# A change to a kernel

A Trainium2 kernel in raw Bass. Each change is traced through the code before it is run; then its result is given, and at the end why.

## The inputs

From the reference program:

~~~python
kernel_name = 'mk_adj_ffn_d1_adj_r2_a705f4'
~~~

The reference program's inputs, by name, type and shape:

~~~text
x: float32 [8, 1024, 128]
adj: int32 [8, 1024, 1024]
L0_gnn_weight: float32 [3, 128, 128]
L0_gnn_w_ih: float32 [384, 128]
L0_gnn_w_hh: float32 [384, 128]
L0_gnn_b_ih: float32 [384]
L0_gnn_b_hh: float32 [384]
L0_ffn_Wg: float32 [128, 8]
L0_ffn_bg: float32 [8]
L0_ffn_W1: float32 [8, 128, 256]
L0_ffn_b1: float32 [8, 256]
L0_ffn_W2: float32 [8, 256, 128]
L0_ffn_b2: float32 [8, 128]
~~~

## The kernel

This version passes the check below. Parts that the changes do not touch are left out, as marked.

~~~python
import concourse.bass as bass
from concourse import mybir
from contextlib import ExitStack
F32 = mybir.dt.float32
R32 = mybir.dt.float32r
I32 = mybir.dt.int32
U32 = mybir.dt.uint32
BF16 = mybir.dt.bfloat16
ALU = mybir.AluOpType
ACT = mybir.ActivationFunctionType
P = 128
B = 8
N = 1024
T = N // P
LAYERS = 3
CH = 512
CT = CH // P
EPS = 1e-5
STG = 4
def f32(ap):
    return ap.bitcast(F32)
def need(eng, sem, value):
    if isinstance(value, int) and value <= 0:
        return
    eng.wait_ge(sem, value)
E = 8
HC = 2
J = E * HC
TOP = 2
ROUNDS = 2
GB = B // ROUNDS
REG = GB * N + CH
NT = GB * N * TOP // CH + E
SPARE = E * REG
RS = SPARE + NT * CH
def gnn_ffn(nc, x, adj, weight, w_ih, w_hh, b_ih, b_hh, Wg, bg, W1, b1, W2, b2, out):
    with ExitStack() as whole:
        def sb(name, shape, dt=F32):
            return whole.enter_context(nc.sbuf_tensor(name, shape, dt))
        def sem(name):
            return whole.enter_context(nc.semaphore(name))
        bank = [whole.enter_context(nc.psum_tensor(f"bank{i}", [P, CH], F32)) for i in range(8)]
        x2 = sb("x2", [P, B * T, P])
        ident = sb("ident", [P, P])
        sorted_x = nc.dram_tensor("sorted_x", (ROUNDS * RS, P), F32, kind="Internal").ap()
        sorted_y = [nc.dram_tensor(f"sorted_y{r}", (NT * CH, P), F32, kind="Internal").ap() for r in range(ROUNDS)]
# ... lines 47 to 50 left out
def graphs(nc, x, adj, weight, w_ih, w_hh, b_ih, b_hh, Wg, bg, bank, x2, ident, sorted_x, slots, counts, sem):
    with ExitStack() as ctx:
        def sb(name, shape, dt=F32):
            return ctx.enter_context(nc.sbuf_tensor(name, shape, dt))
        AG = bank[0:2]
        R, Z, HN, IN = bank[2:6]
        TR = bank[6:8]
        stage = sb("stage", [P, STG, N], I32)
        A = [sb(f"A{i}", [P, T, N], R32) for i in range(2)]
# ... lines 60 to 69 left out
        xn = sb("xn", [P, T, P])
        stats = sb("stats", [P, T, 6])
        mv = sb("mv", [P, T, 2])
        veps = sb("veps", [P, T])
        rstd = sb("rstd", [P, T])
        r_st = sb("r_st", [P, T, 6])
        r_m = sb("r_m", [P, T, 2])
        r_ve = sb("r_ve", [P, T])
        r_rs = sb("r_rs", [P, T])
        wi_hi = sb("wi_hi", [P, LAYERS, 3, P], R32)
        wi_lo = sb("wi_lo", [P, LAYERS, 3, P], R32)
        wh_hi = sb("wh_hi", [P, 3, P], R32)
        wh_lo = sb("wh_lo", [P, 3, P], R32)
# ... lines 83 to 85 left out
        xr = [sb(f"xr{i}", [P, T, P]) for i in range(2)]
# ... lines 87 to 96 left out
        before = sb("before", [P, E, E], BF16)
# ... lines 98 to 125 left out
        ln_stats = sem("ln_stats")
        ln_mv = sem("ln_mv")
        ln_veps = sem("ln_veps")
        ln_rstd = sem("ln_rstd")
        ln_xn = sem("ln_xn")
        prep_hi = sem("prep_hi")
        prep_lo = sem("prep_lo")
        prep_t = sem("prep_t")
        r_stats = sem("r_stats")
        r_mv = sem("r_mv")
        r_veps = sem("r_veps")
        r_rstd = sem("r_rstd")
        r_xr = sem("r_xr")
# ... lines 139 to 141 left out
        scattered = sem("scattered")
        bg_full = sem("bg_full")
        tr_full = sem("tr_full")
        tr_free = sem("tr_free")
# ... lines 146 to 148 left out
        ag_los = sem("ag_los")
# ... lines 150 to 163 left out
        def chunk_no(it, half, l, c):
            return 12 * it + 6 * half + 2 * l + c
        def tr_no(it, half, k):
            if is_first(it, half):
                return k if k < 4 else k - 2
            if is_last(it, half) and k >= 10:
                k -= 2
            return 24 * it + 12 * half - 4 + k
        LAST = 12 * B - 6
        def loop(eng, pair):
            pair(0)
            with eng.Fori(1, B // 2 - 1) as it:
                pair(it)
            pair(B // 2 - 1)
        def is_last(it, half):
            return half == 1 and isinstance(it, int) and it == B // 2 - 1
        def prev(it, half):
            return (it, 0) if half else (it - 1, 1)
        def routed(it, half):
            return not (isinstance(it, int) and it == 0)
        def is_first(it, half):
            return half == 0 and isinstance(it, int) and it == 0
        def hidden(l, what, half=None):
            return what[0] if l == 0 else what[1]
        block = ctx.enter_context(nc.Block())
        @block.sync
        def _(sp):
            av = adj.rearrange("b (t p) n -> b t p n", p=P)
            def rows(b, t, n):
                need(sp, a_made, n - STG + 1)
                sp.dma_start(stage[:, t % STG, :], av[b, t, :, :] if isinstance(b, int)
                             else av[bass.ds(b, 1), t, :, :].rearrange("o p n -> (o p) n")).then_inc(stage_in[t % STG], 16)
            for t in range(T):
                rows(0, t, t)
            sp.dma_start(x2[:, T:B * T, :], x.rearrange("b (t p) d -> p (b t) d", p=P)[:, T:B * T, :]).then_inc(x_in, 16)
            def pair(it):
                for half in range(2):
                    if not is_last(it, half):
                        nxt = 2 * it + half + 1
                        for t in range(T):
                            rows(nxt, t, 8 * nxt + t)
            loop(sp, pair)
        @block.gpsimd
        def _(pool):
            nc.gpsimd.memset(mhalf[:, :], -0.5).then_inc(id_made, 1)
            nc.gpsimd.memset(ident[:, :], 0.0).then_inc(id_made, 1)
            pool.wait_ge(id_made, 2)
            nc.gpsimd.affine_select(out=ident[:, :], in_=ident[:, :], compare_op=ALU.not_equal, fill=1.0,
                                    base=0, pattern=[[-1, P]], channel_multiplier=1).then_inc(id_made, 1)
            nc.gpsimd.memset(ones_row[:, :], 1.0).then_inc(id_made, 1)
            nc.gpsimd.memset(ones[:, :], 1.0).then_inc(id_made, 1)
            nc.gpsimd.memset(earlier[:, :], 1.0).then_inc(id_made, 1)
            nc.gpsimd.memset(before[:, :, :], 1.0).then_inc(id_made, 1)
            nc.gpsimd.memset(offset[:, T, :], 0.0).then_inc(id_made, 1)
            nc.gpsimd.memset(keep_count[:, :], 1.0).then_inc(id_made, 1)
            pool.wait_ge(id_made, 9)
            nc.gpsimd.affine_select(out=earlier[:, :], in_=earlier[:, :], compare_op=ALU.is_gt, fill=0.0,
                                    base=0, pattern=[[1, P]], channel_multiplier=-1).then_inc(id_made, 1)
# ... lines 222 to 228 left out
            ins.then_inc(id_made, 1)
            def result_scale(b):
                pool.wait_ge(r_veps, b + 1)
                nc.gpsimd.tensor_tensor(r_rs[:, :], r_ve[:, :], mhalf[:, :], ALU.pow).then_inc(r_rstd, 1)
            def scatter(b, half, first):
                pool.wait_ge(rows_made, b + 1)
                pool.sem_inc(pool_passed, 1)
                for t in range(first, first + 2):
                    for k in range(TOP):
                        nc.gpsimd.indirect_dma_start(
                            out=sorted_x, out_offset=bass.IndirectOffsetOnAxis(ap=rows_now[:, t, k:k + 1].bitcast(U32), axis=0),
                            in_=xr[half][:, t, :], in_offset=None).then_inc(scattered, 16)
            def input_scale(nb):
                pool.wait_ge(ln_veps, nb + 1)
                nc.gpsimd.tensor_tensor(rstd[:, :], veps[:, :], mhalf[:, :], ALU.pow).then_inc(ln_rstd, 1)
            def input_lo(nb):
                pool.wait_ge(prep_hi, nb + 1)
                need(pool, ag_full, 6 * (nb - 1) + 2)
                nc.gpsimd.tensor_tensor(hN_lo[0][:, :, :], xn[:, :, :], f32(hN_hi[0][:, :, :]),
                                        ALU.subtract).then_inc(prep_lo, 1)
            input_scale(0)
            input_lo(0)
            def keep(it, half, l, c):
                n = chunk_no(it, half, l, c)
                pool.wait_ge(z_done, n + 1)
                if l == 0:
                    pool.wait_ge(prep_t, 4 * (2 * it + half) + 4)
                else:
                    pool.wait_ge(h_done, n - 1)
                need(pool, h_done, n - 1)
                nc.gpsimd.tensor_tensor(zh[c][:, :], zt[c][:, :], hidden(l, hT)[:, c, :],
                                        ALU.mult).then_inc(zh_done, 1)
            def pair(it):
                for half in range(2):
                    more = not is_last(it, half)
                    nb = 2 * it + half + 1
                    for l in range(LAYERS):
                        for c in range(2):
                            keep(it, half, l, c)
                            if l == 0 and c == 0 and not is_first(it, half):
                                result_scale(2 * it + half - 1)
                            if l == 1 and c == 0 and more:
                                input_scale(nb)
                            if routed(it, half) and 1 <= 2 * l + c <= 4:
                                scatter(2 * it + half - 2, half, 2 * (2 * l + c - 1))
                        if l == 1 and more:
                            input_lo(nb)
            loop(pool, pair)
            result_scale(B - 1)
            for b in (B - 2, B - 1):
                for q in range(0, T, 2):
                    scatter(b, b % 2, q)
            pool.wait_ge(scattered, 16 * TOP * T * B)
        @block.scalar
        def _(act):
            act.dma_start(x2[:, 0:T, :], x.rearrange("b (t p) d -> b p t d", p=P)[0, :, :, :]).then_inc(x_in, 16)
            act.dma_start(w_raw, weight.rearrange("i d e -> d i e")).then_inc(w_loaded, 16)
            act.dma_start(wih_raw, w_ih.rearrange("(i j) e -> j i e", j=P)).then_inc(w_loaded, 16)
# ... lines 287 to 290 left out
            act.dma_start(bg_row[:, :], bg.rearrange("(o e) -> o e", o=1)).then_inc(w_loaded, 16)
            def input_hi(nb):
                act.wait_ge(ln_xn, nb + 1)
                need(act, ag_full, 6 * (nb - 1) + 2)
                nc.scalar.activation(hN_hi[0][:, :, :], xn[:, :, :], ACT.Copy).then_inc(prep_hi, 1)
            def input_turned(nb, c, tr, k):
                act.wait_ge(tr_full, tr + 1)
                need(act, zh_done, 6 * (nb - 1) + c + 1)
                need(act, hn_full, 6 * (nb - 1) + c + 1)
                nc.scalar.activation(hT[0][:, c, :], TR[k % 2][:, :], ACT.Copy).then_inc(prep_t, 1)
                nc.scalar.activation(hT_hi[0][:, c, :], TR[k % 2][:, :], ACT.Copy).then_inc(prep_t, 1)
            input_hi(0)
            for c in range(2):
                input_turned(0, c, c, c)
            def node_major_hi(it, half, l, c):
                n = chunk_no(it, half, l, c)
                k = {0: 2, 1: 6}[l] + c
                act.wait_ge(tr_full, tr_no(it, half, k) + 1)
                if c == 0:
                    act.wait_ge(ag_full, n + 2)
                nc.scalar.activation(hN_hi[1][:, CT * c:CT * c + CT, :], TR[k % 2][:, :].rearrange("p (t d) -> p t d", t=CT),
                                     ACT.Copy).then_inc(tok_hi, 1)
            def result_turned(b, c, tr):
                act.wait_ge(tr_full, tr + 1)
                need(act, gate, 7 * (b - 1) + 1)
                nc.scalar.activation(xrT[:, c, :], TR[c][:, :], ACT.Copy).then_inc(tr_free, 1)
            def pair(it):
                for half in range(2):
                    for l in range(LAYERS):
                        for c in range(2):
                            n = chunk_no(it, half, l, c)
                            act.wait_ge(ag_full, n + 1)
                            need(act, in_full, n - 1)
                            nc.scalar.activation(ag_hi[c][:, :], AG[c][:, :], ACT.Copy).then_inc(ag_his, 1)
                        if l == 2 and not is_last(it, half):
                            nb = 2 * it + half + 1
                            for c in range(2):
                                input_turned(nb, c, tr_no(it, half, 8 + c), 8 + c)
                        if l == 1 and not is_first(it, half):
                            for c in range(2):
                                result_turned(2 * it + half - 1, c, tr_no(it, half, 4 + c))
                        for c in range(2):
                            n = chunk_no(it, half, l, c)
                            act.wait_ge(r_full, n + 1)
                            need(act, h_done, n - 1)
                            if is_first(it, half) and l == 0:
                                act.wait_ge(w_split, 4)
                            nc.scalar.activation(rt[c][:, :], R[:, :], ACT.Sigmoid, bias=brz[:, 0:1]).then_inc(r_done, 1)
                            act.wait_ge(z_full, n + 1)
                            nc.scalar.activation(zt[c][:, :], Z[:, :], ACT.Sigmoid, bias=brz[:, 1:2]).then_inc(z_done, 1)
                            if c == 1 and l < 2:
                                node_major_hi(it, half, l, 0)
                            act.wait_ge(t2_done, n + 1)
                            nc.scalar.activation(rt[c][:, :], rt[c][:, :], ACT.Tanh, bias=bcol[:, 2:3]).then_inc(n_done, 1)
                        if l < 2:
                            node_major_hi(it, half, l, 1)
                        if l == 1 and not is_last(it, half):
                            input_hi(2 * it + half + 1)
            loop(act, pair)
            for c in range(2):
                result_turned(B - 1, c, LAST + 2 + c)
        @block.vector
        def _(dve):
            def tile(b, t, n=1):
                at = T * b + t
                v = x2[:, at:at + n, :] if isinstance(at, int) else x2[:, bass.ds(at, n), :]
                return v.rearrange("p o d -> p (o d)") if n == 1 else v
            def moments(b, st, m, ve, s_stats, s_mv, s_veps):
                dve.sem_inc(dve_passed, 1)
                for t in range(T):
                    ins = nc.vector.bn_stats(st[:, t, :], tile(b, t))
                ins.then_inc(s_stats, 1)
                dve.wait_ge(s_stats, b + 1)
                dve.sem_inc(dve_passed, 1)
                for t in range(T):
                    ins = nc.vector.bn_aggr(m[:, t, :], st[:, t, :])
                ins.then_inc(s_mv, 1)
                dve.wait_ge(s_mv, b + 1)
                nc.vector.tensor_scalar(ve[:, :], m[:, :, 1], EPS, None, ALU.add).then_inc(s_veps, 1)
            def normalise(b, dst, m, rs, done):
                for t in range(T):
                    ins = nc.vector.tensor_scalar(dst[:, t, :], tile(b, t), m[:, t, 0:1], rs[:, t:t + 1],
                                                  ALU.subtract, ALU.mult)
                ins.then_inc(done, 1)
            def input_norm(nb):
                dve.wait_ge(x_in, 16 if isinstance(nb, int) and nb == 0 else 32)
                moments(nb, stats, mv, veps, ln_stats, ln_mv, ln_veps)
            def input_apply(nb):
                dve.wait_ge(ln_rstd, nb + 1)
                need(dve, prep_lo, nb)
                need(dve, prep_t, 4 * nb)
                normalise(nb, xn, mv, rstd, ln_xn)
            def result_norm(b, tr):
                dve.wait_ge(tr_free, tr + 1)
                moments(b, r_st, r_m, r_ve, r_stats, r_mv, r_veps)
            def result_apply(b, half):
                dve.wait_ge(r_rstd, b + 1)
                need(dve, scattered, 16 * TOP * T * (b - 1))
                normalise(b, xr[half], r_m, r_rs, r_xr)
            def gates(b, tr):
                m = [7 * b]
                def then(ins):
                    m[0] = m[0] + 1
                    ins.then_inc(gate, 1)
                    dve.wait_ge(gate, m[0])
                dve.wait_ge(tr_full, tr + 1)
                ins = nc.vector.tensor_tensor(sc[:, :, :], TR[0][:, 0:T * E].rearrange("p (t e) -> p t e", t=T),
                                              bgb[:, :].rearrange("p (o e) -> p o e", o=1).to_broadcast([P, T, E]), ALU.add)
                ins.then_inc(tr_free, 1)
                dve.wait_ge(tr_free, tr + 1)
                mine = sc[:, :, :].rearrange("p t (i o) -> p t i o", o=1).to_broadcast([P, T, E, E])
                other = sc[:, :, :].rearrange("p t (o j) -> p t o j", o=1).to_broadcast([P, T, E, E])
                then(nc.vector.tensor_tensor(ties[:, :, :, :], other, mine, ALU.is_equal))
                then(nc.vector.tensor_tensor(beats[:, :, :, :], other, mine, ALU.is_gt))
                lower = before[:, :, :].rearrange("p (o i) j -> p o (i j)", o=1).to_broadcast([P, T, E * E])
                flat = ties[:, :, :, :].rearrange("p t i j -> p t (i j)")
                then(nc.vector.tensor_tensor(flat, flat, lower, ALU.mult))
                then(nc.vector.tensor_tensor(beats[:, :, :, :], beats[:, :, :, :], ties[:, :, :, :], ALU.add))
                then(nc.vector.tensor_reduce(rank[:, :, :], beats[:, :, :, :], mybir.AxisListType.X, ALU.add))
                then(nc.vector.tensor_scalar(sel_bf[:, :, :], rank[:, :, :], TOP - 0.5, None, ALU.is_lt))
                then(nc.vector.tensor_scalar(sel[:, :, :], rank[:, :, :], TOP - 0.5, None, ALU.is_lt))
            def places(b, tr):
                m = [(T + 9) * b]
                def then(ins):
                    m[0] = m[0] + 1
                    ins.then_inc(placed, 1)
                    dve.wait_ge(placed, m[0])
                def at(v, n=1):
                    return v[:, n * b:n * b + n] if isinstance(b, int) else v[:, bass.ds(n * b, n)]
                then(nc.vector.tensor_scalar(offset[:, 0, :], offset[:, T, :], at(keep_count), None, ALU.mult))
                dve.wait_ge(tr_full, tr + 1)
                for t in range(T):
                    then(nc.vector.tensor_tensor(offset[:, t + 1, :], TR[1][:, T * E + E * t:T * E + E * t + E], offset[:, t, :], ALU.add))
                ins = nc.vector.tensor_tensor(pos[:, :, :], TR[1][:, 0:T * E].rearrange("p (t e) -> p t e", t=T),
                                              offset[:, 0:T, :], ALU.add)
                ins.then_inc(tr_free, 1)
                dve.wait_ge(tr_free, tr + 1)
                then(nc.vector.tensor_copy(at(counts[:, :, :].rearrange("p b e -> p (b e)"), E), offset[:, T, :]))
                then(nc.vector.scalar_tensor_tensor(out=pos[:, :, :], in0=pos[:, :, :], scalar=at(round_row), in1=region[:, :, :],
                                                    op0=ALU.add, op1=ALU.add))
                then(nc.vector.tensor_tensor(pos[:, :, :], pos[:, :, :], sel[:, :, :], ALU.mult))
                then(nc.vector.tensor_reduce(high_row[:, :], pos[:, :, :], mybir.AxisListType.X, ALU.max))
                then(nc.vector.tensor_reduce(both_rows[:, :], pos[:, :, :], mybir.AxisListType.X, ALU.add))
                need(dve, scattered, 16 * TOP * T * b)
                then(nc.vector.scalar_tensor_tensor(out=rows_now[:, :, 0], in0=both_rows[:, :], scalar=-1.0, in1=high_row[:, :],
                                                    op0=ALU.add, op1=ALU.subtract))
                then(nc.vector.tensor_scalar(rows_now[:, :, 1], high_row[:, :], -1.0, None, ALU.add))
                then(nc.vector.tensor_copy(at(slots, T * TOP), rows_now[:, :, :].rearrange("p t k -> p (t k)")))
                dve.sem_inc(rows_made, 1)
            def convert(half, t, nb):
                dve.wait_ge(stage_in[t % STG], 16 * (2 * nb + t // STG + 1))
                if t == 0:
                    need(dve, ag_full, 6 * (nb - 1))
                nc.vector.tensor_scalar(A[half][:, t, :], stage[:, t % STG, :], 0, None,
                                        ALU.not_equal).then_inc(a_made, 1)
            def input_turned_lo(nb, c, k):
                dve.wait_ge(prep_t, 4 * nb + 2 * c + 2)
                need(dve, hn_full, 6 * (nb - 1) + c + 1)
                nc.vector.tensor_tensor(hT_lo[0][:, c, :], TR[k % 2][:, :], f32(hT_hi[0][:, c, :]),
                                        ALU.subtract).then_inc(tr_free, 1)
            input_norm(0)
            dve.wait_ge(w_turned, 4)
# ... lines 453 to 458 left out
            nc.vector.tensor_tensor(wh_lo[:, :, :], R[:, 0:384].rearrange("p (i e) -> p i e", i=3),
                                    f32(wh_hi[:, :, :]), ALU.subtract).then_inc(w_split, 1)
            dve.wait_ge(bg_full, 1)
            nc.vector.tensor_copy(bgb[:, :], TR[0][:, 0:E]).then_inc(w_taken, 1)
            fused = [HN, IN, AG[0]]
            input_apply(0)
            dve.wait_ge(w_fused, 1)
            for l in range(LAYERS):
                src = fused[l][:, 0:384].rearrange("p (i e) -> p i e", i=3)
# ... lines 468 to 477 left out
                convert(0, t, 0)
            def node_major_lo(it, half, l, c):
                n = chunk_no(it, half, l, c)
                k = {0: 2, 1: 6}[l] + c
                dve.wait_ge(tok_hi, 8 * it + 4 * half + 2 * l + c + 1)
                nc.vector.tensor_tensor(hN_lo[1][:, CT * c:CT * c + CT, :], TR[k % 2][:, :].rearrange("p (t d) -> p t d", t=CT),
                                        f32(hN_hi[1][:, CT * c:CT * c + CT, :]), ALU.subtract).then_inc(tr_free, 1)
            def residual(b, c, tr):
                dve.wait_ge(tr_full, tr + 1)
                nc.vector.tensor_tensor(tile(b, CT * c, CT), TR[c][:, :].rearrange("p (t d) -> p t d", t=CT),
                                        tile(b, CT * c, CT), ALU.add).then_inc(tr_free, 1)
            def pair(it):
                for half in range(2):
                    more = not is_last(it, half)
                    nb = 2 * it + half + 1
                    for l in range(LAYERS):
# ... lines 494 to 498 left out
                        for c in range(2):
                            n = chunk_no(it, half, l, c)
                            dve.wait_ge(ag_his, n + 1)
                            nc.vector.tensor_tensor(ag_lo[c][:, :], AG[c][:, :], f32(ag_hi[c][:, :]),
                                                    ALU.subtract).then_inc(ag_los, 1)
                        if l == 0 and not is_first(it, half):
                            result_norm(nb - 2, tr_no(it, half, 1))
                        if l == 1 and not is_first(it, half):
                            result_apply(nb - 2, 1 - half)
                        if more:
                            if l == 1:
                                input_norm(nb)
                            if l == 2:
                                for c in range(2):
                                    input_turned_lo(nb, c, c)
                        for c in range(2):
                            n = chunk_no(it, half, l, c)
                            dve.wait_ge(r_done, n + 1)
                            dve.wait_ge(hn_full, n + 1)
                            nc.vector.scalar_tensor_tensor(out=rt[c][:, :], in0=HN[:, :], scalar=bcol[:, 5:6],
                                                           in1=rt[c][:, :], op0=ALU.add, op1=ALU.mult).then_inc(t_done, 1)
                            dve.wait_ge(t_done, n + 1)
                            dve.wait_ge(in_full, n + 1)
                            nc.vector.tensor_tensor(rt[c][:, :], IN[:, :], rt[c][:, :], ALU.add).then_inc(t2_done, 1)
                            if c == 1 and l < 2:
                                node_major_lo(it, half, l, 0)
                            if c == 1 and l == 2 and not is_first(it, half):
                                gates(nb - 2, tr_no(it, half, 10))
                            if more:
                                for t in [[0], [1, 2], [3], [4, 5], [6], [7]][2 * l + c]:
                                    convert((half + 1) % 2, t, nb)
                            dve.wait_ge(n_done, n + 1)
                            dve.wait_ge(z_done, n + 1)
                            nc.vector.scalar_tensor_tensor(out=rt[c][:, :], in0=zt[c][:, :], scalar=1.0, in1=rt[c][:, :],
                                                           op0=ALU.subtract, op1=ALU.mult).then_inc(v_done, 1)
                            dve.wait_ge(v_done, n + 1)
                            dve.wait_ge(zh_done, n + 1)
                            nc.vector.tensor_tensor(hT[1][:, c, :], zh[c][:, :], rt[c][:, :],
                                                    ALU.subtract).then_inc(h_done, 1)
                            if l < 2:
                                dve.wait_ge(h_done, n + 1)
                                nc.vector.tensor_copy(hT_hi[1][:, c, :], hT[1][:, c, :]).then_inc(hhi_done, 1)
                                dve.wait_ge(hhi_done, 8 * it + 4 * half + 2 * l + c + 1)
                                nc.vector.tensor_tensor(hT_lo[1][:, c, :], hT[1][:, c, :], f32(hT_hi[1][:, c, :]),
                                                        ALU.subtract).then_inc(hlo_done, 1)
                        if l < 2:
                            node_major_lo(it, half, l, 1)
                        if l == 1 and more:
                            input_apply(nb)
            loop(dve, pair)
            places(B - 2, LAST - 1)
            for c in range(2):
                residual(B - 1, c, LAST + c)
            result_norm(B - 1, LAST + 1)
            result_apply(B - 1, 1)
            gates(B - 1, LAST + 4)
            places(B - 1, LAST + 5)
        @block.tensor
        def _(pe):
# ... lines 558 to 569 left out
            ins.then_inc(w_fused, 1)
            def input_turn(nb, c, tr, k):
                pe.wait_ge(ln_xn, nb + 1)
                need(pe, tr_free, tr - 1)
                for t in range(CT):
                    ins = nc.tensor.transpose(TR[k % 2][:, P * t:P * t + P], xn[:, CT * c + t, :], ident[:, :])
                ins.then_inc(tr_full, 1)
            def output_turn(n, c, tr, k):
                pe.wait_ge(h_done, n + 1)
                need(pe, tr_free, tr - 1)
                for t in range(CT):
                    ins = nc.tensor.transpose(TR[k % 2][:, P * t:P * t + P], hT[1][:, c, P * t:P * t + P], ident[:, :])
                ins.then_inc(tr_full, 1)
            def aggregate(it, half, l, c, part):
                n = chunk_no(it, half, l, 0)
                g = half
                for t in range(CT * part, CT * part + CT):
                    for h in (hidden(l, hN_hi), hidden(l, hN_lo)):
                        ins = nc.tensor.matmul(AG[c][:, :], h[:, t, :], A[g][:, t, CH * c:CH * c + CH],
                                               start=(t == 0 and h is hidden(l, hN_hi)),
                                               stop=(t == T - 1 and h is hidden(l, hN_lo)))
                if part == 1:
                    ins.then_inc(ag_full, 1)
# ... lines 593 to 596 left out
            def from_h(it, half, l, c):
                n = chunk_no(it, half, l, c)
                b = 2 * it + half
                if l == 0:
                    pe.wait_ge(prep_t, 4 * b + 2 * c + 2)
                else:
                    pe.wait_ge(hlo_done, 8 * it + 4 * half + 2 * (l - 1) + c + 1)
                r_hi, r_lo = hidden(l, hT_hi)[:, c, :], hidden(l, hT_lo)[:, c, :]
                need(pe, r_done, n)
                products(R, wh_hi[:, 0, :], wh_lo[:, 0, :], r_hi, r_lo, True, False)
                need(pe, z_done, n)
                products(Z, wh_hi[:, 1, :], wh_lo[:, 1, :], r_hi, r_lo, True, False)
                need(pe, t_done, n)
                products(HN, wh_hi[:, 2, :], wh_lo[:, 2, :], r_hi, r_lo, True, True).then_inc(hn_full, 1)
            def from_ag(it, half, l, c):
                n = chunk_no(it, half, l, c)
                pe.wait_ge(ag_los, n + 1)
                r_hi, r_lo = ag_hi[c][:, :], ag_lo[c][:, :]
                products(R, wi_hi[:, l, 0, :], wi_lo[:, l, 0, :], r_hi, r_lo, False, True).then_inc(r_full, 1)
                products(Z, wi_hi[:, l, 1, :], wi_lo[:, l, 1, :], r_hi, r_lo, False, True).then_inc(z_full, 1)
                need(pe, t2_done, n)
                products(IN, wi_hi[:, l, 2, :], wi_lo[:, l, 2, :], r_hi, r_lo, True, True).then_inc(in_full, 1)
# ... lines 619 to 621 left out
            pe.wait_ge(w_split, 4)
            def result_turn(b, half, c, tr):
                pe.wait_ge(r_xr, b + 1)
                pe.wait_ge(tr_free, tr - 1)
                for t in range(CT):
                    ins = nc.tensor.transpose(TR[c][:, P * t:P * t + P], xr[half][:, CT * c + t, :], ident[:, :])
                ins.then_inc(tr_full, 1)
            def scores(b, tr, turned_before=True):
                pe.wait_ge(tr_free, tr - 1 if turned_before else tr)
                for t in range(T):
                    ins = nc.tensor.matmul(TR[0][:, E * t:E * t + E], xrT[:, t // CT, P * (t % CT):P * (t % CT) + P],
                                           wg[:, :], start=True, stop=True)
                ins.then_inc(tr_full, 1)
            def count(b, tr):
                pe.wait_ge(gate, 7 * b + 6)
                pe.wait_ge(tr_free, tr - 1)
                flat = sel_bf[:, :, :].rearrange("p t e -> p (t e)")
                nc.tensor.matmul(TR[1][:, 0:T * E], earlier[:, :], flat, start=True, stop=True)
                nc.tensor.matmul(TR[1][:, T * E:2 * T * E], ones[:, :], flat, start=True, stop=True).then_inc(tr_full, 1)
            def pair(it):
                for half in range(2):
                    b = 2 * it + half
                    for l in range(LAYERS):
                        n = chunk_no(it, half, l, 0)
                        if l > 0:
                            output_turn(n - 2, 0, tr_no(it, half, 2 if l == 1 else 6), 0)
                        if l == 0:
                            pe.wait_ge(tr_free, 2 if is_first(it, half) else tr_no(*prev(it, half), 9) + 1)
                        from_h(it, half, l, 0)
                        if l == 0:
                            pe.wait_ge(prep_lo, b + 1)
                            pe.wait_ge(a_made, 8 * b + CT)
                        else:
                            pe.wait_ge(tr_free, tr_no(it, half, 2 if l == 1 else 6) + 1)
                        for c in range(2):
                            need(pe, ag_los, n - 1 + c)
                            aggregate(it, half, l, c, 0)
                        if l > 0:
                            output_turn(n - 1, 1, tr_no(it, half, 3 if l == 1 else 7), 1)
                        elif not is_first(it, half):
                            if routed(it, half):
                                count(b - 2, tr_no(*prev(it, half), 11))
                            for c in range(2):
                                output_turn(n - 2 + c, c, tr_no(it, half, c), c)
                        if l == 0:
                            pe.wait_ge(a_made, 8 * b + T)
                        else:
                            pe.wait_ge(tr_free, tr_no(it, half, 3 if l == 1 else 7) + 1)
                        aggregate(it, half, l, 0, 1)
                        aggregate(it, half, l, 1, 1)
                        if l == 2 and not is_last(it, half):
                            for c in range(2):
                                input_turn(b + 1, c, tr_no(it, half, 8 + c), c)
                        if l == 2 and not is_first(it, half):
                            scores(b - 1, tr_no(it, half, 10))
                        if l == 1 and not is_first(it, half):
                            for c in range(2):
                                result_turn(b - 1, 1 - half, c, tr_no(it, half, 4 + c))
                        from_ag(it, half, l, 0)
                        from_h(it, half, l, 1)
                        from_ag(it, half, l, 1)
            loop(pe, pair)
            count(B - 2, LAST - 1)
# ... lines 685 to 690 left out
def experts(nc, W1, b1, W2, b2, out, bank, x2, ident, sorted_x, sorted_y, slots, counts, sem):
    M = ROUNDS * NT
    KT = GB * N // CH
    WW = 2 * HC * P
    with ExitStack() as ctx:
        def sb(name, shape, dt=F32):
            return ctx.enter_context(nc.sbuf_tensor(name, shape, dt))
        U = bank[0:4]
        XT = bank[4:6]
        Y, OT = bank[6:8]
# ... lines 701 to 776 left out
        def there(m):
            return not isinstance(m, int) or 0 <= m < M
        def loop(eng, step, end):
            for n in range(-3, 4):
                step(n, n % 2)
            with eng.Fori(2, end // 2) as i:
                for k in range(2):
                    step(2 * i + k, k)
            for n in range(end, M + 1):
                step(n, n % 2)
        FIRST = NT + 4
        FETCH = 2
        GATHER_STEPS = GB * T // FETCH
        SUMS = [FIRST + T // FETCH * q + 6 for q in range(GB)]
# ... lines 791 to 925 left out
        def _(dve):
            m = [0]
            def then(ins):
                m[0] += 1
                ins.then_inc(tab, 1)
                dve.wait_ge(tab, m[0])
            AX = mybir.AxisListType.X
# ... lines 933 to 1060 left out
_INS = ['x', 'adj', 'L0_gnn_weight', 'L0_gnn_w_ih', 'L0_gnn_w_hh', 'L0_gnn_b_ih', 'L0_gnn_b_hh', 'L0_ffn_Wg',
        'L0_ffn_bg', 'L0_ffn_W1', 'L0_ffn_b1', 'L0_ffn_W2', 'L0_ffn_b2']
def kernel(**inputs):
# ... lines 1064 to 1069 left out
    for name in _INS:
        a = _np.ascontiguousarray(inputs[name])
        arrays[f"in_{name}_dram"] = a
        args.append(nc.dram_tensor(f"in_{name}_dram", a.shape, _mybir.dt.from_np(a.dtype), kind="ExternalInput").ap())
    args.append(nc.dram_tensor("out_0_dram", (8, 1024, 128), _mybir.dt.float32, kind="ExternalOutput").ap())
# ... lines 1075 to 1078 left out
~~~

## The check

Each version is built for the chip and then run in the instruction-level simulator with its race detector on. The run must end, and the outputs must be finite and agree with the reference within bounds. A version can fail by a data race, a semaphore race, a deadlock, NaN or inf, wrong values, a read of memory that it has not written, or a refusal by the build. The simulator fills memory that was never written with NaN and refuses most reads of bytes that still belong to an earlier tile.

## Change 1, to the kernel above

~~~diff
--- before.py
+++ after.py
@@ -72,10 +72,12 @@
         mv = sb("mv", [P, T, 2])
         veps = sb("veps", [P, T])
         rstd = sb("rstd", [P, T])
+        shift = sb("shift", [P, T])
         r_st = sb("r_st", [P, T, 6])
         r_m = sb("r_m", [P, T, 2])
         r_ve = sb("r_ve", [P, T])
         r_rs = sb("r_rs", [P, T])
+        r_sh = sb("r_sh", [P, T])
         wi_hi = sb("wi_hi", [P, LAYERS, 3, P], R32)
         wi_lo = sb("wi_lo", [P, LAYERS, 3, P], R32)
         wh_hi = sb("wh_hi", [P, 3, P], R32)
@@ -165,7 +167,7 @@
             return 12 * it + 6 * half + 2 * l + c
         def tr_no(it, half, k):
             if is_first(it, half):
-                return k if k < 4 else k - 2
+                return k if k < 6 else k - 2
             if is_last(it, half) and k >= 10:
                 k -= 2
             return 24 * it + 12 * half - 4 + k
@@ -230,10 +232,12 @@
             def result_scale(b):
                 pool.wait_ge(r_veps, b + 1)
                 nc.gpsimd.tensor_tensor(r_rs[:, :], r_ve[:, :], mhalf[:, :], ALU.pow).then_inc(r_rstd, 1)
-            def scatter(b, half, first):
+                pool.wait_ge(r_rstd, 2 * b + 1)
+                nc.gpsimd.tensor_tensor(r_sh[:, :], r_sh[:, :], r_rs[:, :], ALU.mult).then_inc(r_rstd, 1)
+            def scatter(b, half, first, end):
                 pool.wait_ge(rows_made, b + 1)
                 pool.sem_inc(pool_passed, 1)
-                for t in range(first, first + 2):
+                for t in range(first, end):
                     for k in range(TOP):
                         nc.gpsimd.indirect_dma_start(
                             out=sorted_x, out_offset=bass.IndirectOffsetOnAxis(ap=rows_now[:, t, k:k + 1].bitcast(U32), axis=0),
@@ -241,6 +245,8 @@
             def input_scale(nb):
                 pool.wait_ge(ln_veps, nb + 1)
                 nc.gpsimd.tensor_tensor(rstd[:, :], veps[:, :], mhalf[:, :], ALU.pow).then_inc(ln_rstd, 1)
+                pool.wait_ge(ln_rstd, 2 * nb + 1)
+                nc.gpsimd.tensor_tensor(shift[:, :], shift[:, :], rstd[:, :], ALU.mult).then_inc(ln_rstd, 1)
             def input_lo(nb):
                 pool.wait_ge(prep_hi, nb + 1)
                 need(pool, ag_full, 6 * (nb - 1) + 2)
@@ -265,19 +271,18 @@
                     for l in range(LAYERS):
                         for c in range(2):
                             keep(it, half, l, c)
-                            if l == 0 and c == 0 and not is_first(it, half):
-                                result_scale(2 * it + half - 1)
-                            if l == 1 and c == 0 and more:
-                                input_scale(nb)
-                            if routed(it, half) and 1 <= 2 * l + c <= 4:
-                                scatter(2 * it + half - 2, half, 2 * (2 * l + c - 1))
                         if l == 1 and more:
+                            input_scale(nb)
+                        if l == 2 and more:
                             input_lo(nb)
+                        if routed(it, half):
+                            scatter(2 * it + half - 2, half, 3 * l, min(3 * l + 3, T))
+                        if l == 0 and not is_first(it, half):
+                            result_scale(2 * it + half - 1)
             loop(pool, pair)
             result_scale(B - 1)
             for b in (B - 2, B - 1):
-                for q in range(0, T, 2):
-                    scatter(b, b % 2, q)
+                scatter(b, b % 2, 0, T)
             pool.wait_ge(scattered, 16 * TOP * T * B)
         @block.scalar
         def _(act):
@@ -299,12 +304,28 @@
                 need(act, hn_full, 6 * (nb - 1) + c + 1)
                 nc.scalar.activation(hT[0][:, c, :], TR[k % 2][:, :], ACT.Copy).then_inc(prep_t, 1)
                 nc.scalar.activation(hT_hi[0][:, c, :], TR[k % 2][:, :], ACT.Copy).then_inc(prep_t, 1)
+            def normalise(b, dst, rs, sh, done):
+                for t in range(T):
+                    at = T * b + t
+                    src = x2[:, at, :] if isinstance(at, int) else x2[:, bass.ds(at, 1), :].rearrange("p o d -> p (o d)")
+                    ins = nc.scalar.activation(dst[:, t, :], src, ACT.Identity, bias=sh[:, t:t + 1], scale=rs[:, t:t + 1])
+                ins.then_inc(done, 1)
+            def input_apply(nb):
+                act.wait_ge(ln_rstd, 2 * nb + 2)
+                need(act, prep_lo, nb)
+                need(act, tr_full, (0, 2, 8)[nb] if isinstance(nb, int) and nb < 3 else 12 * nb - 18)
+                normalise(nb, xn, rstd, shift, ln_xn)
+            def result_apply(b, half):
+                act.wait_ge(r_rstd, 2 * b + 2)
+                need(act, scattered, 16 * TOP * T * (b - 1))
+                normalise(b, xr[half], r_rs, r_sh, r_xr)
+            input_apply(0)
             input_hi(0)
             for c in range(2):
                 input_turned(0, c, c, c)
             def node_major_hi(it, half, l, c):
                 n = chunk_no(it, half, l, c)
-                k = {0: 2, 1: 6}[l] + c
+                k = 2 + 2 * l + c
                 act.wait_ge(tr_full, tr_no(it, half, k) + 1)
                 if c == 0:
                     act.wait_ge(ag_full, n + 2)
@@ -316,19 +337,17 @@
                 nc.scalar.activation(xrT[:, c, :], TR[c][:, :], ACT.Copy).then_inc(tr_free, 1)
             def pair(it):
                 for half in range(2):
+                    more = not is_last(it, half)
+                    nb = 2 * it + half + 1
                     for l in range(LAYERS):
                         for c in range(2):
                             n = chunk_no(it, half, l, c)
                             act.wait_ge(ag_full, n + 1)
                             need(act, in_full, n - 1)
                             nc.scalar.activation(ag_hi[c][:, :], AG[c][:, :], ACT.Copy).then_inc(ag_his, 1)
-                        if l == 2 and not is_last(it, half):
-                            nb = 2 * it + half + 1
-                            for c in range(2):
-                                input_turned(nb, c, tr_no(it, half, 8 + c), 8 + c)
-                        if l == 1 and not is_first(it, half):
-                            for c in range(2):
-                                result_turned(2 * it + half - 1, c, tr_no(it, half, 4 + c))
+                            if l == 2 and c == 0 and not is_first(it, half):
+                                for k in range(2):
+                                    result_turned(nb - 2, k, tr_no(it, half, 6 + k))
                         for c in range(2):
                             n = chunk_no(it, half, l, c)
                             act.wait_ge(r_full, n + 1)
@@ -338,15 +357,22 @@
                             nc.scalar.activation(rt[c][:, :], R[:, :], ACT.Sigmoid, bias=brz[:, 0:1]).then_inc(r_done, 1)
                             act.wait_ge(z_full, n + 1)
                             nc.scalar.activation(zt[c][:, :], Z[:, :], ACT.Sigmoid, bias=brz[:, 1:2]).then_inc(z_done, 1)
+                            if l == 2 and more:
+                                input_turned(nb, c, tr_no(it, half, 8 + c), 8 + c)
                             if c == 1 and l < 2:
                                 node_major_hi(it, half, l, 0)
                             act.wait_ge(t2_done, n + 1)
                             nc.scalar.activation(rt[c][:, :], rt[c][:, :], ACT.Tanh, bias=bcol[:, 2:3]).then_inc(n_done, 1)
+                        if l == 1 and not is_first(it, half):
+                            result_apply(nb - 2, 1 - half)
                         if l < 2:
                             node_major_hi(it, half, l, 1)
-                        if l == 1 and not is_last(it, half):
-                            input_hi(2 * it + half + 1)
+                        if l == 1 and more:
+                            input_apply(nb)
+                        if l == 2 and more:
+                            input_hi(nb)
             loop(act, pair)
+            result_apply(B - 1, 1)
             for c in range(2):
                 result_turned(B - 1, c, LAST + 2 + c)
         @block.vector
@@ -355,7 +381,7 @@
                 at = T * b + t
                 v = x2[:, at:at + n, :] if isinstance(at, int) else x2[:, bass.ds(at, n), :]
                 return v.rearrange("p o d -> p (o d)") if n == 1 else v
-            def moments(b, st, m, ve, s_stats, s_mv, s_veps):
+            def moments(b, st, m, ve, sh, s_stats, s_mv, s_veps):
                 dve.sem_inc(dve_passed, 1)
                 for t in range(T):
                     ins = nc.vector.bn_stats(st[:, t, :], tile(b, t))
@@ -366,27 +392,16 @@
                     ins = nc.vector.bn_aggr(m[:, t, :], st[:, t, :])
                 ins.then_inc(s_mv, 1)
                 dve.wait_ge(s_mv, b + 1)
+                nc.vector.tensor_scalar(sh[:, :], m[:, :, 0], -1.0, None, ALU.mult)
                 nc.vector.tensor_scalar(ve[:, :], m[:, :, 1], EPS, None, ALU.add).then_inc(s_veps, 1)
-            def normalise(b, dst, m, rs, done):
-                for t in range(T):
-                    ins = nc.vector.tensor_scalar(dst[:, t, :], tile(b, t), m[:, t, 0:1], rs[:, t:t + 1],
-                                                  ALU.subtract, ALU.mult)
-                ins.then_inc(done, 1)
             def input_norm(nb):
                 dve.wait_ge(x_in, 16 if isinstance(nb, int) and nb == 0 else 32)
-                moments(nb, stats, mv, veps, ln_stats, ln_mv, ln_veps)
-            def input_apply(nb):
-                dve.wait_ge(ln_rstd, nb + 1)
-                need(dve, prep_lo, nb)
-                need(dve, prep_t, 4 * nb)
-                normalise(nb, xn, mv, rstd, ln_xn)
+                need(dve, ln_xn, nb)
+                moments(nb, stats, mv, veps, shift, ln_stats, ln_mv, ln_veps)
             def result_norm(b, tr):
                 dve.wait_ge(tr_free, tr + 1)
-                moments(b, r_st, r_m, r_ve, r_stats, r_mv, r_veps)
-            def result_apply(b, half):
-                dve.wait_ge(r_rstd, b + 1)
-                need(dve, scattered, 16 * TOP * T * (b - 1))
-                normalise(b, xr[half], r_m, r_rs, r_xr)
+                need(dve, r_xr, b)
+                moments(b, r_st, r_m, r_ve, r_sh, r_stats, r_mv, r_veps)
             def gates(b, tr):
                 m = [7 * b]
                 def then(ins):
@@ -461,7 +476,6 @@
             dve.wait_ge(bg_full, 1)
             nc.vector.tensor_copy(bgb[:, :], TR[0][:, 0:E]).then_inc(w_taken, 1)
             fused = [HN, IN, AG[0]]
-            input_apply(0)
             dve.wait_ge(w_fused, 1)
             for l in range(LAYERS):
                 src = fused[l][:, 0:384].rearrange("p (i e) -> p i e", i=3)
@@ -478,10 +492,14 @@
                 convert(0, t, 0)
             def node_major_lo(it, half, l, c):
                 n = chunk_no(it, half, l, c)
-                k = {0: 2, 1: 6}[l] + c
+                k = 2 + 2 * l + c
                 dve.wait_ge(tok_hi, 8 * it + 4 * half + 2 * l + c + 1)
                 nc.vector.tensor_tensor(hN_lo[1][:, CT * c:CT * c + CT, :], TR[k % 2][:, :].rearrange("p (t d) -> p t d", t=CT),
                                         f32(hN_hi[1][:, CT * c:CT * c + CT, :]), ALU.subtract).then_inc(tr_free, 1)
+            def converts(half, nb, more, *tiles):
+                if more:
+                    for t in tiles:
+                        convert((half + 1) % 2, t, nb)
             def residual(b, c, tr):
                 dve.wait_ge(tr_full, tr + 1)
                 nc.vector.tensor_tensor(tile(b, CT * c, CT), TR[c][:, :].rearrange("p (t d) -> p t d", t=CT),
@@ -501,16 +519,8 @@
                             dve.wait_ge(ag_his, n + 1)
                             nc.vector.tensor_tensor(ag_lo[c][:, :], AG[c][:, :], f32(ag_hi[c][:, :]),
                                                     ALU.subtract).then_inc(ag_los, 1)
-                        if l == 0 and not is_first(it, half):
-                            result_norm(nb - 2, tr_no(it, half, 1))
-                        if l == 1 and not is_first(it, half):
-                            result_apply(nb - 2, 1 - half)
-                        if more:
-                            if l == 1:
-                                input_norm(nb)
-                            if l == 2:
-                                for c in range(2):
-                                    input_turned_lo(nb, c, c)
+                        if l == 2:
+                            converts(half, nb, more, 6)
                         for c in range(2):
                             n = chunk_no(it, half, l, c)
                             dve.wait_ge(r_done, n + 1)
@@ -522,11 +532,12 @@
                             nc.vector.tensor_tensor(rt[c][:, :], IN[:, :], rt[c][:, :], ALU.add).then_inc(t2_done, 1)
                             if c == 1 and l < 2:
                                 node_major_lo(it, half, l, 0)
-                            if c == 1 and l == 2 and not is_first(it, half):
-                                gates(nb - 2, tr_no(it, half, 10))
-                            if more:
-                                for t in [[0], [1, 2], [3], [4, 5], [6], [7]][2 * l + c]:
-                                    convert((half + 1) % 2, t, nb)
+                            if l == 2 and more:
+                                input_turned_lo(nb, c, c)
+                            if l == 0 and c == 0:
+                                converts(half, nb, more, 0)
+                            if l == 1 and c == 0 and more:
+                                input_norm(nb)
                             dve.wait_ge(n_done, n + 1)
                             dve.wait_ge(z_done, n + 1)
                             nc.vector.scalar_tensor_tensor(out=rt[c][:, :], in0=zt[c][:, :], scalar=1.0, in1=rt[c][:, :],
@@ -541,16 +552,21 @@
                                 dve.wait_ge(hhi_done, 8 * it + 4 * half + 2 * l + c + 1)
                                 nc.vector.tensor_tensor(hT_lo[1][:, c, :], hT[1][:, c, :], f32(hT_hi[1][:, c, :]),
                                                         ALU.subtract).then_inc(hlo_done, 1)
+                            if l == 2 and c == 0:
+                                converts(half, nb, more, 7)
                         if l < 2:
                             node_major_lo(it, half, l, 1)
-                        if l == 1 and more:
-                            input_apply(nb)
+                        if l == 0 and not is_first(it, half):
+                            result_norm(nb - 2, tr_no(it, half, 1))
+                        if l < 2:
+                            converts(half, nb, more, *((1,), (2, 3, 4, 5))[l])
+                        if l == 2 and not is_first(it, half):
+                            gates(nb - 2, tr_no(it, half, 10))
             loop(dve, pair)
             places(B - 2, LAST - 1)
             for c in range(2):
                 residual(B - 1, c, LAST + c)
             result_norm(B - 1, LAST + 1)
-            result_apply(B - 1, 1)
             gates(B - 1, LAST + 4)
             places(B - 1, LAST + 5)
         @block.tensor
@@ -644,7 +660,7 @@
                     for l in range(LAYERS):
                         n = chunk_no(it, half, l, 0)
                         if l > 0:
-                            output_turn(n - 2, 0, tr_no(it, half, 2 if l == 1 else 6), 0)
+                            output_turn(n - 2, 0, tr_no(it, half, 2 * l), 0)
                         if l == 0:
                             pe.wait_ge(tr_free, 2 if is_first(it, half) else tr_no(*prev(it, half), 9) + 1)
                         from_h(it, half, l, 0)
@@ -652,13 +668,14 @@
                             pe.wait_ge(prep_lo, b + 1)
                             pe.wait_ge(a_made, 8 * b + CT)
                         else:
-                            pe.wait_ge(tr_free, tr_no(it, half, 2 if l == 1 else 6) + 1)
-                        for c in range(2):
-                            need(pe, ag_los, n - 1 + c)
-                            aggregate(it, half, l, c, 0)
+                            pe.wait_ge(tr_free, tr_no(it, half, 2 * l) + 1)
+                        need(pe, ag_los, n - 1)
+                        aggregate(it, half, l, 0, 0)
                         if l > 0:
-                            output_turn(n - 1, 1, tr_no(it, half, 3 if l == 1 else 7), 1)
-                        elif not is_first(it, half):
+                            output_turn(n - 1, 1, tr_no(it, half, 2 * l + 1), 1)
+                        need(pe, ag_los, n)
+                        aggregate(it, half, l, 1, 0)
+                        if l == 0 and not is_first(it, half):
                             if routed(it, half):
                                 count(b - 2, tr_no(*prev(it, half), 11))
                             for c in range(2):
@@ -666,19 +683,20 @@
                         if l == 0:
                             pe.wait_ge(a_made, 8 * b + T)
                         else:
-                            pe.wait_ge(tr_free, tr_no(it, half, 3 if l == 1 else 7) + 1)
+                            pe.wait_ge(tr_free, tr_no(it, half, 2 * l + 1) + 1)
                         aggregate(it, half, l, 0, 1)
+                        if l == 2 and not is_first(it, half):
+                            for c in range(2):
+                                result_turn(b - 1, 1 - half, c, tr_no(it, half, 6 + c))
                         aggregate(it, half, l, 1, 1)
                         if l == 2 and not is_last(it, half):
-                            for c in range(2):
-                                input_turn(b + 1, c, tr_no(it, half, 8 + c), c)
+                            input_turn(b + 1, 0, tr_no(it, half, 8), 0)
+                        from_ag(it, half, l, 0)
+                        if l == 2 and not is_last(it, half):
+                            input_turn(b + 1, 1, tr_no(it, half, 9), 1)
+                        from_h(it, half, l, 1)
                         if l == 2 and not is_first(it, half):
-                            scores(b - 1, tr_no(it, half, 10))
-                        if l == 1 and not is_first(it, half):
-                            for c in range(2):
-                                result_turn(b - 1, 1 - half, c, tr_no(it, half, 4 + c))
-                        from_ag(it, half, l, 0)
-                        from_h(it, half, l, 1)
+                            scores(b - 1, tr_no(it, half, 10), not is_last(it, half))
                         from_ag(it, half, l, 1)
             loop(pe, pair)
             count(B - 2, LAST - 1)
~~~

### Trace

1. The diff, hunk by hunk.
 - New SBUF `shift` and `r_sh`, [P, T] F32, 32 bytes per partition each.
 - `tr_no`: in the first half only k ≥ 6 drops by 2.
 - Pool: `result_scale` and `input_scale` each gain an in-place multiply and a second increment of `r_rstd`/`ln_rstd`. `scatter` takes an end; the calls move, and `input_lo` goes to l == 2.
 - ACT: gains `normalise`, `input_apply` and `result_apply`. `result_turned` moves to l == 2, `input_turned` into the c loop, `input_hi` to l == 2.
 - DVE: `moments` writes `sh`; normalising is gone; `input_norm`, `result_norm`, `gates` and the converts move.
 - PE: turns are renumbered, aggregates interleaved, `result_turn`, `input_turn` and `scores` moved.

2. Do the numbers on TR[0]/TR[1] still follow issue order? First half: initial turns 0, 1; outputs k=2,3 (l=1) and 4,5 (l=2); inputs 8,9 → 6,7. That is eight turns. The next half has base 12-4=8: 0,1 outputs, 2,3, 4,5, `result_turn` 6,7, input 8,9, scores 10, and count 11 in the following half. In b=1 count is number 19, and b=2 has base 20. In the last half 8,9 are absent, base 80, scores 88, count `LAST - 1` = 89. The sequence is gapless, and parity agrees with the bank used.

3. Can `tr_free`, raised by DVE and ACT, meet a wait with the wrong increment? Before `result_turn`, PE waits for `tr_no(it, half, 2 * l + 1) + 1` = base+6, so 0..5 are all free. Input 8 waits for base+7, which only ACT's freeing of 6 gives. Input 9 waits for base+8, meaning 7. Could DVE's freeing of 8 stand in for 7? `input_turned_lo` waits on `prep_t`, raised by ACT's `input_turned`, and that stands after both `result_turned` calls on ACT, whose queue the Trainium skill calls strict FIFO. So 7 precedes 8. Scores waits for base+9, freeing of 8; in the last half `not is_last` is False, so it waits for `tr` = base+8, which includes 6 and 7. Either way both halves of `xrT` are written.

4. Is `xn` overwritten too early? `input_apply(nb)` writes it on ACT. Its readers for nb-1: `input_hi`, earlier on ACT and confirmed by Pool; `input_lo`, covered by `need(act, prep_lo, nb)`; the PE transposes, covered by `tr_full`. Their last one is number 12(nb-2)-4+9, count 12nb-18. For nb=3 this is 18: base 8 + 9 + 1. For nb=2 the table gives 8, and for nb=1 it gives 2. All agree.

5. `shift` and `r_sh`: who writes before whom? DVE writes `sh` from `m`, after `dve.wait_ge(s_mv, b + 1)`, then `ve`, whose completion raises `s_veps`. `sh` carries no increment; does Pool see it? DVE is strict FIFO with a drain between operations, and the later instruction's completion covers the earlier one. Pool waits `ln_veps`, raises `ln_rstd` to 2nb+1, waits for it, multiplies in place, and raises it to 2nb+2; ACT waits for 2nb+2. With nb=0: 1, 2, 2. With b=7: 15, 16, 16. Reuse: DVE waits `need(dve, ln_xn, nb)` or `r_xr` ≥ b before rewriting, and Pool cannot rewrite `rstd` before the new `veps`. Closed in both directions.

6. Operands: `ACT.Identity` with `scale=rs[:, t:t + 1]` and `bias=sh[:, t:t + 1]`. The Trainium skill's ScalarE page gives func(scale * in + bias) with per-partition [128,1] operands. The value x*rstd - mean*rstd equals the former formula up to fp32 rounding. Flipping a near-tied expert choice is a small risk.

7. `x2`: ACT reads image nb before its residual. The residual of that image waits on `tr_full` from its hidden state, downstream of `ln_xn`. `result_apply` reads after the residual through `tr_free` → `bn_stats` → `r_veps` → `r_rstd`. The input DMA is covered by DVE's `x_in` wait in the same chain.

8. `xr[half]`: `result_apply(b')` waits for 256*(b'-1) on `scattered`. Could DMAs of image b'-1 fill that count? `places(b'-1)` waits for the same 256*(b'-1) before rewriting `rows_now`, and `scatter(b'-1)` waits `rows_made`. So none of them starts sooner. Its loop call falls in the left-out DVE lines, unchanged. Scatter trips are 0..2, 3..5, 6..7: all eight tiles, 256 per image.

9. Deadlock over the middle half b=2. DVE runs `result_norm(1)` in l=0 after its c loop; Pool scatters and then `result_scale(1)`; ACT at the end of l=1 runs `result_apply(1)`; PE's `result_turn` in l=2 waits `r_xr` ≥ 2. No back edge there. `input_norm(3)` runs in DVE's l=1, c=0; Pool's `input_scale(3)` follows keep(1,1), needing `z_done` and `h_done` n-1, both independent of it. ACT `input_apply(3)` follows `node_major_hi(1,1)`, which needs PE's output turn 5; PE reaches that after `aggregate(0,0)`, which needs only slot 4 freed in DVE's c=1.

10. In l=2: ACT does ag_hi 0, then `result_turned`, needing PE's 6 and 7, issued before `aggregate(1,1)`; then ag_hi 1. PE's input 8 waits for 6 freed; `from_ag(0)` follows `ag_los`; input 9 waits for 7. ACT's c=0 sigmoids precede `input_turned` 8; DVE frees 8 after t2 of c=0, needing `from_ag(0)`, already issued. Scores then goes through, and `from_ag(1)` follows. `gates` at the end of DVE's l=2 waits only on scores. ACT `input_hi`, Pool `input_lo`, then the last scatter: the next half's `places` waits on it, and nothing in that chain waits on `places`. No cycle.

11. Converts: 0 | 1 | 2,3,4,5 | 6 | 7, in order; stage slots refill after `a_made` n-3, so tile 5 needs tile 1. The A buffer's reuse stays behind `need(dve, ag_full, 6 * (nb - 1))`.

12. The aggregates: chunk 0 waits `ag_los` n-1 (chunk n-2 copied), and chunk 1 waits n. Each AG bank has its readers finished. TR turns that both ACT and DVE read: ACT first, DVE after `prep_t` or `tok_hi`, so no same-bank overlap between these two reads.

13. Tail: `result_apply(7)` waits for 1536, met by images 0..5; Pool runs `result_scale(7)` before scatter(6); `places(7)` waits for 1792, image 6. It drains. The PE tail lines are left out and its numbers keep `LAST`.

14. Weighing: no fault was found. The riskiest new access is ACT's overwrite of `xn`, closed by `need(act, tr_full, ...)` with `prep_lo`. The remaining doubt lies in the left-out lines and in rounding at the expert choice. The forecast is that the version passes.

Verdict before the run: it passes the check (chance of passing: 83 in 100).

### Result

The version passed the check.

## Why change 1 passed

A near version deadlocked:

~~~text
DeadlockException: Deadlock detected!
simulate(): machine quiescent with 16 timeline(s) still parked — deadlock:
  core 0 I-1065: parked on SemWait { wait: SyncWait { sync_type: semaphore, id: 132, ant_name: Some("tr_full"), wait_mode: sem_ge_imm, wait_value: Some(18), wait_reg: None }, receive_overhead_ns: 8 }
  core 0 I-2287: parked on SemWait { wait: SyncWait { sync_type: semaphore, id: 136, ant_name: Some("ag_his"), wait_mode: sem_ge_imm, wait_value: Some(11), wait_reg: None }, receive_overhead_ns: 7 }
[cut]
~~~

From that version to this one:

~~~diff
--- before.py
+++ after.py
@@ -314,5 +314,5 @@
                 act.wait_ge(ln_rstd, 2 * nb + 2)
                 need(act, prep_lo, nb)
-                need(act, tr_full, 4 * nb if isinstance(nb, int) and nb <= 1 else 12 * nb - 6)
+                need(act, tr_full, (0, 2, 8)[nb] if isinstance(nb, int) and nb < 3 else 12 * nb - 18)
                 normalise(nb, xn, rstd, shift, ln_xn)
             def result_apply(b, half):
~~~

The easiest break is the wait in front of ACT's overwrite of `xn`. `input_apply(nb)` runs at the end of l == 1, so its `tr_full` count must stay below the input turns of image nb; as a guard for `xn` it is to cover those of image nb-1.

The line `need(act, tr_full, (0, 2, 8)[nb] if isinstance(nb, int) and nb < 3 else 12 * nb - 18)` does both. Turns 0 and 1 give 2, first-half turns 6 and 7 give 8, and for nb=3 turns 16 and 17 give 18. The rule comes from the code.

The near version asked 12 * nb - 6, which is 18 for nb=2, in half b=1 (base 8). Turns 16 and 17 are image 2's own `input_turn`, and PE first waits `pe.wait_ge(ln_xn, nb + 1)`, here 3. That third increment comes from the very `normalise` which ACT holds behind the wait, so the cycle closes on every schedule.

The message prints `tr_full` with wait_value 18. It also prints `ag_his` at 11, which fits DVE's `dve.wait_ge(ag_his, n + 1)` at chunk 10 (b=1, l=2, c=0), behind the stuck ACT. The matching of ids to lines is likely, since the output is cut. For nb=1 the near version's 4 is already met: `node_major_hi` for l=1, c=1 needs turn 5, hence 6.

On a chip. No chip run of this version is shown, and a pass in the simulator leaves that open.

The trace in hindsight. The forecast was right. Step 4 decided it: its counts 2, 8 and 18 are exact, but it tested only for early overwriting. Steps 9 and 10 never put this `tr_full` wait into the deadlock walk, the side on which the near version fell.

Step 9's "needs only slot 4 freed" is false: `need(pe, ag_los, n - 1)` and the waits of `from_h` also stand there. Step 10's "nothing in that chain waits on `places`" is false as worded: `scatter` waits `rows_made`, raised by `places` of an earlier image.

Step 5 leaned on the DVE drain, which the Trainium skill says is no data-visibility fence. The pass settles the rounding doubt for these inputs. Steps 7, 8 and 13 rest partly on left-out lines.

To carry over. When normalising moves to an engine that waits on a count of transposes, check that the count covers the previous image's last input turn on every trip, special first trips included, and does not include turns that need this normalising.
